# A change to a kernel

A Trainium2 kernel in raw Bass. Each change is traced through the code before it is run; then its result is given, and at the end why.

## The inputs

From the reference program:

~~~python
kernel_name = 'mk_adj_resnorm_d1_adj_r2_fb550d'
_drawn_inputs = setup_inputs
def setup_inputs(seed: int=0):
    np.random.seed(seed)
    _w = jnp.asarray
    def _rec_inputs():
        import jax
        import jax.numpy as jnp
        _gk = jax.random.key(seed)
        x = 7.22e-05 + 1 * jax.random.normal(jax.random.fold_in(_gk, 1), (2048, 512), jnp.float32)
        _w = (1.0 + jnp.arange(2048, dtype=jnp.float32)) ** (-0.5)
        _w = _w / _w.mean()
        _pij = jnp.clip(0.000976562 * _w[:, None] * _w[None, :], 0.0, 1.0)
        _a = jax.random.uniform(jax.random.fold_in(_gk, 2), (2048, 2048)) < _pij
        _a = jnp.logical_or(_a, jnp.swapaxes(_a, -1, -2))
        _a = jnp.logical_or(_a, jnp.eye(2048, dtype=bool))
        _af = _a.astype(jnp.float32)
        _d = jnp.maximum(_af.sum(-1), 1.0) ** (-0.5)
        _af = _af * _d[..., :, None] * _d[..., None, :]
        adj = _af
        return (x, adj)
    x, adj = _rec_inputs()
    def _L0_gnn_setup():
        import jax, jax.numpy as jnp
        import numpy as np
        N = 4096
        D = 512
        def adjacent_mat(adj):
            adj = adj + jnp.eye(adj.shape[0], dtype=adj.dtype)
            deg = jnp.sum(adj, axis=1)
            dinv = jnp.where(deg > 0, deg ** (-0.5), 0.0).astype(adj.dtype)
            return dinv[:, None] * adj * dinv[None, :]
        key = jax.random.key(seed)
        k1, k2 = jax.random.split(key)
        x = jax.random.normal(k1, (N, D), dtype=jnp.float32)
        Coefficient2 = 1e-08 * jnp.ones((N, N), dtype=jnp.float32)
        A = jax.random.uniform(k2, (N, N), dtype=jnp.float32)
        return {'x': x, 'Coefficient2': Coefficient2, 'A': A}
    _L0_gnn_all = _L0_gnn_setup()
    _L0_gnn_in = {k: v for k, v in _L0_gnn_all.items() if k in ()}
    del _L0_gnn_all
    return {'x': x, 'adj': adj}
def setup_inputs(seed=0):
    import zlib
    import numpy as np
    out = dict(_drawn_inputs(seed))
    spreads = {}
    factors = {}
    for name, (base, spread) in spreads.items():
        noise = np.random.default_rng([zlib.crc32(name.encode()), seed]).standard_normal(out[name].shape)
        drawn = base * np.exp(spread * noise) if base else spread * noise
        out[name] = jnp.asarray(drawn.astype(out[name].dtype))
    for name, factor in factors.items():
        out[name] = (out[name] * factor).astype(out[name].dtype)
    return out
~~~

## The kernel

This version passes the check below. Parts that the changes do not touch are left out, as marked.

~~~python
def build(nc, x, adj, out):
    from contextlib import ExitStack
    import concourse.bass as bass
    from concourse import mybir
    F32, F32R = mybir.dt.float32, mybir.dt.float32r
    ALU = mybir.AluOpType
    ACT = mybir.ActivationFunctionType
    AXIS = mybir.AxisListType
    P = 128
    N, D = x.shape
    NB = N // P
    G = 4
    NR = NB - G
    CB = 4
    NC = NB // CB
    S = 32
    NS = P // S
    SLOTS = 6
    KEPT = 4
    HALVED = 5
    FIRST_LOW = [5, 6, 8]
    F = 4
    PANEL = NB * P * F
    LOT = G * P * F
    EPS = 1e-5
    TINY = 1e-30
    REST = [4, 5, 6, 7, 8, 1, 9, 2, 10, 3, 11]
    H = D // 2
    HK = NB // 2
    PAIRS = NB // 2
    KK = [4, 5, 6, 7, 0, 1, 2, 3]
    EARLY_TURNS = {NB - 4: 1, NB - 3: 1, NB - 2: 1}
    ON_FLY = 5
    B11, T1, T2, T3, T4, B21, B22 = range(7)
    TURNED = [m for i in range(PAIRS) for m in (i, i + HK)]
    HALVES = [2, 3, 2, 2, 2, 3, 3, 3, 1]
    LATE = 26
    PRODUCTS = [("a11", B11), ("s1", T1), ("s2", T2), ("s4", B22), ("s3", T3), ("a12", B21), ("a22", T4)]
    RING = 4
# ... lines 40 to 44 left out
    scratch = nc.dram_tensor("turned_rows", [NB, 2, P, CB, 2 * P], F32, kind="Internal").ap()
    scratch_tiles = scratch.rearrange("m e (s b) t g -> m e t b s g", b=S)
    ctx = ExitStack()
    with ctx:
        place = [1152]
        def at(name, shape, dt, offset):
            return nc.alloc_sbuf_tensor_at(name, shape, dt, offset=offset)
        def room(size):
            offset = place[0]
            place[0] += -(-size // 32) * 32
            return offset
        def sb(name, shape, dt):
            size = F
            for n in shape[1:]:
                size *= n
            return at(name, shape, dt, room(size))
        def sem(name):
            return ctx.enter_context(nc.semaphore(name))
# ... lines 63 to 68 left out
        store_lo = at("store_lo", [P, NB, NR - 1, P], F32R, store_at)
# ... lines 70 to 73 left out
        col_acc = sb("col_acc", [P, NB - 1, P], F32)
        c0_at = room(PANEL)
        c0 = at("c0", [P, NB, P], F32, c0_at)
        c0_lo = at("c0_lo", [P, NB, P], F32R, c0_at)
        lots_at = room(KEPT * 2 * LOT)
        lots_s, lots_r = [[at(f"lots_{name}{j}", [P, n, 2, G, P], dt, where) for j, (n, where) in
                           enumerate(((KEPT, lots_at), (SLOTS - KEPT, w_hi_at + PANEL)))]
                          for name, dt in (("s", F32), ("r", F32R))]
        SLOT = HK * P * F
        strips_late = at("strips_late", [P, NS, 2, P], F32, w_hi_at)
        turned_late = at("turned_late", [P, CB, 2, P], F32, w_hi_at + SLOT)
        strips = [at(f"strips{e}", [P, NS, 2, P], F32, early_at + (1 + e) * SLOT) for e in range(2)]
        turned = [at(f"turned{e}", [P, CB, 2, P], F32, early_at + (3, 0)[e] * SLOT) for e in range(2)]
        zs_at = early_at + 4 * SLOT
        z_top = at("z_top", [P, D], F32, zs_at)[:]
        z_bot = at("z_bot", [P, D], F32, zs_at + D * F)[:]
        ze_at = zs_at + 2 * D * F
        w_next = at("w_next", [P, NB, P], F32R, ze_at)
        Z_PLACE = [2, 3, 4, 1, 0]
        z_early, z_early_r = [at(f"z_early{name}", [P, ON_FLY, 3, CB, P], dt, ze_at)
                              for name, dt in (("", F32), ("_r", F32R))]
        assert ze_at + ON_FLY * 3 * CB * P * F <= place[0]
        def z_part(c, b, n, h, rounded=True):
            if c < ON_FLY and b in (B11, B21, B22):
                q = (B11, B21, B22).index(b)
                of = (z_early_r if rounded else z_early)[:, Z_PLACE[c], q:q + n]
                return of.rearrange("p n (h a) c -> p n h a c", h=2)[:, :, h]
            if c < ON_FLY:
                p, q = REST[c], b - T1
            elif b in (T2, T3, T4):
                p, q = KK[c] + HK, b - T2
            else:
                p, q = KK[c], (B11, T1, B21, B22).index(b)
            of = (store_lo if rounded else store)[:, CB * q:CB * q + CB * n, p - 1]
            return of.rearrange("p (n h a) c -> p n h a c", n=n, h=2)[:, :, h]
        def slot_pair(name, where):
            return at(name, [P, HK, P], F32, where)[:], at(f"{name}_r", [P, HK, P], F32R, where)[:]
        u_hi_at = u_lo_at - NB * D * F
        sides = [
            {"a11": early_at + SLOT, "a21": early_at + 2 * SLOT, "a22": early_at, "s1": early_at + 3 * SLOT,
             "a11_lo": u_hi_at, "a12": u_hi_at + SLOT, "s2": u_hi_at + 2 * SLOT, "s4": u_hi_at + 3 * SLOT},
            {"a11": u_hi_at + 4 * SLOT, "a21": u_hi_at + 5 * SLOT, "a22": u_hi_at + 6 * SLOT,
             "s1": u_hi_at + 7 * SLOT, "a11_lo": u_lo_at + 4 * SLOT, "a12": u_lo_at + 5 * SLOT,
             "s2": u_lo_at + 6 * SLOT, "s4": u_lo_at + 7 * SLOT}]
        side_f, side_r = [], []
        for e, of in enumerate(sides):
            pairs = {name: slot_pair(f"{name}_{e}", where) for name, where in of.items()}
            side_f.append({name: pair[0] for name, pair in pairs.items()})
            side_r.append({name: pair[1] for name, pair in pairs.items()})
            side_f[e]["s3"], side_r[e]["s3"] = pairs["a21"]
        ring = [at(f"ring{r}", [P, HK, P], F32R, where)[:] for r, where in
                enumerate((w_hi_at + PANEL, w_hi_at + PANEL + SLOT, u_lo_at, u_lo_at + SLOT))]
        xy = [at(f"xy{e}", [P, 2, D], F32, u_lo_at + (2 + e) * SLOT) for e in range(2)]
# ... lines 127 to 136 left out
        dinv = sb("dinv", [P, NB], F32)
        dinv_half = sb("dinv_half", [P, NB], F32)
        stats = sb("stats", [P, 2, 6], F32)
        mean_var = sb("mean_var", [P, 2, 2], F32)
        minus_mean = sb("minus_mean", [P, 2], F32)
        var_eps = sb("var_eps", [P, 2], F32)
        rstd = sb("rstd", [P, 2], F32)
        ps = ctx.enter_context(nc.psum_tensor("ps", [P, 8, CB * P], F32))
        acc_last = [ps[:, m] for m in range(G)]
        acc_first = ps[:, G]
        idle = ps[:, G + 1, 0:P]
        csum = ps[:, G + 1]
        tp = [ps[:, n].rearrange("p (b c) -> p b c", c=P) for n in (G + 2, G + 3)]
        parked = [ps[:, m].rearrange("p (b c) -> p b c", c=P) for m in range(G)]
        acc_rest = [ps[:, G + 3], csum, ps[:, G + 2]]
        acc_x = [ps[:, 0, 0:H], ps[:, 1, 0:H]]
        acc_y, acc_z = ps[:, 2, 0:H], ps[:, 3, 0:H]
        s_const = sem("constants_made")
        s_ident = sem("ident_made")
        s_in = [sem(f"step_loaded{k}") for k in range(NB)]
        s_half = [sem(f"step_half_loaded{k}") for k in range(1, HALVED)]
        s_tail = [sem(f"row_tail_loaded{k}") for k in range(1, HALVED)]
        s_in0 = [sem(f"step0_part_loaded{h}") for h in range(3)]
        s_tm0 = sem("row0_mirrored_in_psum")
        s_x = [sem(f"x_loaded{k}") for k in range(NB)]
        s_tc = sem("cols_transposed")
        s_add = sem("row_chunk_added")
        s_c0 = sem("col0_chunk_stored")
        s_d0 = sem("col0_diag_added")
        s_diag = sem("store_diag_added")
        s_diagl = sem("lot_diag_added")
        s_tm = sem("row_mirrored_in_psum")
# ... lines 169 to 195 left out
        s_kept = [sem(f"turned_stored{e}") for e in range(2)]
        s_zt = sem("z_top_made")
        s_zb = sem("z_bottom_made")
        s_zd = sem("z_difference_made")
        s_zh = sem("z_hi_ready")
        s_zl = sem("z_lo_ready")
        s_u8 = sem("first_u_tiles_done")
        s_raw = {name: [sem(f"{name}_loaded{e}") for e in range(2)] for name in ("a11", "a12", "a21", "a22")}
        s_sum = sem("sum_made")
        s_s3 = sem("third_sum_made")
        s_hi2 = sem("hi2_ready")
        s_lo2 = sem("lo2_ready")
        s_mm2 = sem("product_done")
        s_x2 = [sem(f"x2_loaded{e}") for e in range(2)]
        s_c = sem("product_added")
        s_stat = sem("stats_made")
        s_var = sem("var_made")
        s_mean = sem("minus_mean_made")
        s_veps = sem("var_eps_made")
        s_rstd = sem("rstd_made")
        s_sub = sem("mean_subtracted")
        s_y = sem("y_normalised")
        s_out = [sem(f"out_stored{e}") for e in range(2)]
        block = ctx.enter_context(nc.Block())
        def slot_of(k):
            return KEPT + k if k < SLOTS - KEPT else k % KEPT
        def lot(k, lots, part):
            j = slot_of(k)
            return lots[0][:, j, part] if j < KEPT else lots[1][:, j - KEPT, part]
        def lot_sum(k):
            return lot(k, lots_s, 0)
        def lot_lo(k):
            return lot(k, lots_r, 0)
        def lot_hi(k):
            return lot(k, lots_r, 1)
        def row(k, b0, b1):
            if b1 == 1:
                return c0[:, 0:1]
            if b0 >= NR:
                return lot_sum(k)[:, b0 - NR:b1 - NR]
            return store[:, k, b0 - 1:b1 - 1]
        def col(k, b0, b1):
            if k == NB - 2:
                return col_slots[2][:, NB - 5:NB - 4]
            return c0[:, b0:b1] if k == 0 else col_slots[(k - 1) % 3][:, b0 - k - 1:b1 - k - 1]
        def chunks_of(k):
            if k == 0:
                return [(0, 1), (1, 5), (5, 9), (9, NR), (NR, NB)]
            return [(b, min(b + CB, NR)) for b in range(k, NR, CB)] + [(max(k, NR), NB)]
        def chunk_at(k):
            return sum(len(chunks_of(j)) for j in range(k))
        def mirrors_of(k):
            parts = [(i, max(b0, k + 1), b1) for i, (b0, b1) in enumerate(chunks_of(k)) if b1 > k + 1]
            return parts[-1:] + parts[:-1]
        def mirror_at(k):
            return sum(len(mirrors_of(j)) for j in range(1, min(k, NR)))
        MIRRORS = mirror_at(NR)
        FIRST = chunks_of(0)[1:]
        FIRST = [(0, FIRST[0][1])] + FIRST[1:]
        def first_group(k):
            return next(n for n, (b0, b1) in enumerate(FIRST) if b0 <= k < b1)
        def near_chunk(k):
            return chunk_at(k) + next(i for i, (b0, b1) in enumerate(chunks_of(k)) if b0 <= k + 1 < b1) + 1
        def last_part(k):
            return (max(k + 2, NR), NB) if k + 2 < NB else None
        def main_part(k):
            return (k + 2, NR) if k + 2 < NR else None
        def last_parts(k):
            return sum(last_part(j) is not None for j in range(k))
        def main_parts(k):
            return sum(main_part(j) is not None for j in range(k))
        def done_by(k):
            if k < 1 or k >= NR:
                return (G + 1) * max(k, 0)
            return (G + 1) * k - (2 if k < 3 else 3 if k < 8 else G + 1)
        def bank_of(k, i):
            return i % 2 if k < 2 else 0
        def hi_of(n):
            return w_next if n == 1 else w_hi[:, (n + 1) % 2 if n == 0 else n % 2]
        def parts_after(n):
            if n < ON_FLY:
                return n, True, True
            c = ON_FLY + (n - ON_FLY) // 2
            return c, (n - ON_FLY) % 2 == 0, (n - ON_FLY) % 2 == 1
        def source_of(m):
            if m >= NR:
                return acc_last[m - NR]
            return acc_first if m == 0 else acc_rest[REST.index(m) % 3]
        def strips_of(h):
            return strips[h % 2] if h < LATE else strips_late
        def turned_of(h):
            return turned[h % 2] if h < LATE else turned_late
        SUMS = ["s1", "s2", "s4"]
        def low_of(j):
            i, (name, _) = j // 7, PRODUCTS[j % 7]
            return side_r[i % 2]["a11_lo" if name == "a11" else name]
        def raw_of(j):
            i, (name, _) = j // 7, PRODUCTS[j % 7]
            return side_f[i % 2][name]
        LAST = 7 * PAIRS
        @block.sync
        def _(sp):
            def load_first():
                for h, (b0, b1) in enumerate(((1, 5), (5, NR), (NR, NB))):
                    sp.dma_start(c0[:, b0:b1], a_cols[0, :, b0:b1]).then_inc(s_in0[h], 16)
                    if h == 0:
                        sp.dma_start(c0[:, 0:1], a_rows[0, :, 0:1]).then_inc(s_in0[h], 16)
                    sp.dma_start(row(0, b0, b1), a_rows[0, :, b0:b1]).then_inc(s_in0[h], 16)
                sp.dma_start(u_x[:, 0], x_rows[0]).then_inc(s_x[0], 16)
            def load_step(k):
                early = s_half[k - 1] if k < HALVED else s_in[k]
                if k < HALVED:
                    sp.dma_start(row(k, k, k + CB), a_rows[k, :, k:k + CB]).then_inc(early, 16)
                elif k < NR:
                    sp.dma_start(store[:, k, k - 1:NR - 1], a_rows[k, :, k:NR]).then_inc(early, 16)
                if k < NB - 1:
# ... lines 312 to 315 left out
                    if k < HALVED:
                        sp.dma_start(row(k, k + CB, NR), a_rows[k, :, k + CB:NR]).then_inc(s_tail[k - 1], 16)
                    if b < NB:
                        sp.dma_start(col(k, b, NB), a_cols[k, :, b:NB]).then_inc(s_in[k], 16)
# ... lines 320 to 324 left out
            def load_strips(h):
                m, e = TURNED[h // 2], h % 2
                for s in (0, 2, 1, 3):
                    sp.dma_start(strips_of(h)[S * s:S * s + S].rearrange("p u g c -> p u (g c)"),
                                 a_strips[m, e, s]).then_inc(s_strip[e], 16)
            def keep_turned(h):
                m, e = TURNED[h // 2], h % 2
                sp.wait_ge(s_turn, 2 * h + 2)
                sp.dma_start(scratch[m, e], turned_of(h).rearrange("p t g c -> p t (g c)")).then_inc(s_kept[e], 16)
            def load_side(i, name):
                e, (row2, half) = i % 2, (int(name[1]) - 1, int(name[2]) - 1)
                done = {"a11": 1, "a12": 6, "a21": 5, "a22": 7}[name]
                if i >= 2:
                    sp.wait_ge(s_mm2, 7 * (i - 2) + done)
                    if name == "a11":
                        sp.wait_ge(s_s3, i - 1)
                for t in range(CB):
                    sp.dma_start(side_f[e][name][S * t:S * t + S].rearrange("p (s g) c -> p s (g c)", s=NS),
                                 scratch_tiles[i + HK * row2, half, t]).then_inc(s_raw[name][e], 16)
            def load_x(i):
                e = i % 2
                if i >= 2:
                    sp.wait_ge(s_out[e], 32 * (i // 2))
                for r in range(2):
                    sp.dma_start(xy[e][:, r], x_rows[i + HK * r]).then_inc(s_x2[e], 16)
            def store_out(i, r):
                sp.wait_ge(s_y, 2 * i + r + 1)
                sp.dma_start(out_rows[i + HK * r], xy[i % 2][:, r]).then_inc(s_out[i % 2], 16)
            load_first()
            for k in range(1, NB):
# ... lines 355 to 398 left out
        def _(pool):
# ... lines 400 to 408 left out
            def accumulate(k, b0, b1, signal):
                nc.gpsimd.tensor_tensor(col_acc[:, b0 - 1:b1 - 1], col_acc[:, b0 - 1:b1 - 1], row(k, b0, b1),
                                        ALU.add).then_inc(signal, 1)
            def invert_root(k):
                pool.wait_ge(s_safe, k + 1)
                nc.gpsimd.tensor_tensor(deg_pow[:, k:k + 1], deg_safe[:, k:k + 1], mhalf[:],
                                        ALU.pow).then_inc(s_pow, 1)
                pool.wait_ge(s_pow, k + 1)
                pool.wait_ge(s_pos, k + 1)
                nc.gpsimd.tensor_tensor(dinv[:, k:k + 1], deg_pow[:, k:k + 1], deg_pos[:, k:k + 1],
                                        ALU.mult).then_inc(s_dinv, 1)
            for k in range(NB):
                invert_root(k)
                if k >= 1 and main_part(k):
                    pool.wait_ge(s_ul, k + 1)
                    pool.wait_ge(s_wlo, k + 1)
                    accumulate(k, *main_part(k), s_cb)
                if k + 1 < NB - 1:
                    pool.wait_ge(s_add, near_chunk(k + 1))
                    pool.wait_ge(s_ca, last_parts(k + 1))
                    pool.wait_ge(s_cb, main_parts(k + 1))
                    pool.wait_ge(s_near, k + 1)
                    accumulate(k + 1, k + 2, k + 3, s_near)
                if 1 <= k < NR:
                    diag = store[:, k, k - 1]
                    nc.gpsimd.tensor_tensor(diag, diag, ident2[:], ALU.add).then_inc(s_diag, 1)
            def z_difference(c, out_, a, b, op):
                nc.gpsimd.tensor_tensor(z_part(c, out_, 1, 1, False)[:, 0], a, b, op).then_inc(s_zd, 1)
            def half_of(z, h):
                return z[:, h * H:h * H + H].rearrange("p (a c) -> p a c", c=P)
            def rest_low(n):
                tiles = slice(NB - CB, NB)
                pool.wait_ge(s_hi, NC * n + NC)
                nc.gpsimd.tensor_tensor(store_lo[:, tiles, REST[n] - 1], store[:, tiles, REST[n] - 1],
                                        hi_of(n)[:, tiles], ALU.subtract).then_inc(s_lop, 1)
            def third_sum(i):
                f = side_f[i % 2]
                pool.wait_ge(s_sum, 3 * i + 2)
                nc.gpsimd.tensor_tensor(f["s3"], f["a11"], f["a21"], ALU.subtract).then_inc(s_s3, 1)
            pool.wait_ge(s_cb, main_parts(NB))
            pool.wait_ge(s_near, NB - 1)
            rest_low(1)
            rest_low(2)
            for n in range(len(REST)):
# ... lines 453 to 455 left out
                if top:
                    pool.wait_ge(s_zt, c + 1)
                    z_difference(c, T1, half_of(z_top, 1), half_of(z_top, 0), ALU.subtract)
                if bottom:
                    pool.wait_ge(s_zb, c + 1)
                    z_difference(c, T3, half_of(z_bot, 1), half_of(z_top, 1), ALU.subtract)
                    pool.wait_ge(s_zd, 4 * c + 2)
                    z_difference(c, T2, z_part(c, T3, 1, 1, False)[:, 0], half_of(z_top, 0), ALU.add)
                    pool.wait_ge(s_zd, 4 * c + 3)
                    z_difference(c, T4, half_of(z_bot, 0), z_part(c, T2, 1, 1, False)[:, 0], ALU.subtract)
                if n == 0:
                    rest_low(3)
                elif 2 <= n < len(REST) - 2:
                    rest_low(n + 2)
            def rstd_of(q):
                j = q % 2
                if q < 2 * PAIRS - 2:
                    pool.wait_ge(s_var, q + 1)
                    nc.gpsimd.tensor_scalar(minus_mean[:, j:j + 1], mean_var[:, j, 0:1], -1.0, None,
                                            ALU.mult).then_inc(s_mean, 1)
                    nc.gpsimd.tensor_scalar(var_eps[:, j:j + 1], mean_var[:, j, 1:2], EPS, None,
                                            ALU.add).then_inc(s_veps, 1)
                pool.wait_ge(s_veps, q + 1)
                nc.gpsimd.tensor_tensor(rstd[:, j:j + 1], var_eps[:, j:j + 1], mhalf[:], ALU.pow).then_inc(s_rstd, 1)
            for i in range(PAIRS):
                if i + 1 < PAIRS:
                    third_sum(i + 1)
                for r in range(2):
                    rstd_of(2 * i + r)
        @block.tensor
        def _(pe):
            def passes(out_, hi, lo, mov_hi, mov_lo, first, last, onto=False):
                nc.tensor.matmul(out_, hi, mov_hi, start=first, stop=False, skip_group_check=onto)
                nc.tensor.matmul(out_, hi, mov_lo, start=False, stop=False, skip_group_check=onto)
                return nc.tensor.matmul(out_, lo, mov_hi, start=False, stop=last, skip_group_check=onto)
            def keep_busy(n):
                for _ in range(n):
                    nc.tensor.transpose(idle, ident[:], ident[:])
            def first_step():
                for i, (b0, b1) in enumerate(chunks_of(0)):
                    if i == 2:
                        keep_busy(19)
                    if i in (0, 2, 4):
                        pe.wait_ge(s_in0[i // 2], 48 if i == 0 else 32)
                    if i >= 2:
                        pe.wait_ge(s_add, i - 1)
                    for b in range(b0, b1):
                        last = nc.tensor.transpose(tp[i % 2][:, b - b0], c0[:, b], ident[:])
                    last.then_inc(s_tc, 1)
                    if i >= 2:
                        mirror_first(i - 1)
                mirror_first(NC)
            def mirror_first(i):
                b0, b1 = chunks_of(0)[i]
                pe.wait_ge(s_add, i + 1)
                for b in range(b0, b1):
                    last = nc.tensor.transpose(parked[i - 1][:, b - b0], row(0, b, b + 1)[:, 0], ident[:])
                last.then_inc(s_tm0, 1)
            def transpose_cols(k, i, b0, b1):
                pe.wait_ge(s_add, chunk_at(k) + i - (k == 1 and i > 0))
                if k > NR + 1:
                    pe.wait_ge(s_mlo, k - 1 - NR)
                for b in range(b0, b1):
                    src = row(k, b, b + 1) if b == k else col(k, b, b + 1)
                    last = nc.tensor.transpose(tp[bank_of(k, i)][:, b - b0], src[:, 0], ident[:])
                last.then_inc(s_tc, 1)
            def mirror(k, n, i, b0, b1):
                pe.wait_ge(s_add, chunk_at(k) + i + 1)
                if n:
                    pe.wait_ge(s_mir, n)
                for b in range(b0, b1):
                    last = nc.tensor.transpose(tp[1][:, b - b0], row(k, b, b + 1)[:, 0], ident[:])
                last.then_inc(s_tm, 1)
            def mirror_corner(k):
                pe.wait_ge(s_diagl, k - NR + 1)
                pe.wait_ge(s_add, chunk_at(k + 2))
                for b in range(k + 1, NB):
                    last = nc.tensor.transpose(tp[0][:, b - k - 1], row(k, b, b + 1)[:, 0], ident[:])
                last.then_inc(s_tm, 1)
            def col_sums(k):
                pe.wait_ge(s_near, k)
                pe.wait_ge(s_deg, k)
                nc.tensor.matmul(csum[:, k:k + 1], col_acc[:, k - 1], ones[:], start=True, stop=True).then_inc(s_ones, 1)
            def multiply_unit(k, m):
                if m == 0:
# ... lines 541 to 554 left out
            def multiply_rest(n, tiles):
                p = REST[n]
                for t in tiles:
                    if n == 0 and t == 0:
                        pe.wait_ge(s_mir, MIRRORS)
                    if t % CB == 0:
                        if n >= 1 and t == NB - CB:
                            pe.wait_ge(s_lop, n)
                        else:
                            pe.wait_ge(s_lo, NC * n + t // CB + 1 - max(n - 1, 0))
                    last = passes(acc_rest[n % 3], hi_of(n)[:, t], store_lo[:, t, p - 1], u_hi[:, t], u_lo[:, t],
                                  t == 0, t == NB - 1)
                    if n == len(REST) - 1 and t == HK - 1:
                        last.then_inc(s_u8, 1)
                if t == NB - 1:
                    last.then_inc(s_mm, 1)
            pe.wait_ge(s_ident, 2)
            keep_busy(20)
# ... lines 573 to 613 left out
                    pe.wait_ge(s_mlo, G - 1)
                elif n > 2:
                    c, top, _ = parts_after(n - 3)
                    if REST[n - 3] < HK:
                        pe.wait_ge(s_zt, c + 1)
                    else:
                        pe.wait_ge(s_zb, c + 1)
                multiply_rest(n, range(NB))
            def multiply2(i, s):
                j, (_, b) = 7 * i + s, PRODUCTS[s]
                acc = (acc_x[i % 2], acc_z, acc_x[i % 2], acc_z, acc_x[i % 2], acc_y, acc_x[i % 2])[s]
                seen = (7 * (i - 1), 7 * (i - 1) + 4, 7 * i + 1, 7 * i + 2, 7 * i + 3, 7 * (i - 1) + 6, 7 * i + 5)[s]
                pe.wait_ge(s_lo2, j + 1)
                if seen > 0:
                    pe.wait_ge(s_c, seen)
                hi, lo = ring[j % RING], low_of(j)
                for c in range(HK):
                    if i == 0 and c == HK - 1:
                        pe.wait_ge(s_zl, 4 * c + (1 if b == B11 else 2 if b == T1 else 3 if b in (B21, B22) else 4))
                    last = passes(acc, hi[:, KK[c]], lo[:, KK[c]], z_part(c, b, 1, 0)[:, 0], z_part(c, b, 1, 1)[:, 0],
                                  s in (0, 1, 5) and c == 0, c == HK - 1, s in (2, 3, 4, 6))
                last.then_inc(s_mm2, 1)
            pe.wait_ge(s_zl, 4 * HK - 4)
            for i in range(PAIRS):
                for s in range(7):
                    multiply2(i, s)
        @block.scalar
        def _(act):
            def lot_high(k):
                if k < NR:
                    act.wait_ge(s_add, chunk_at(k + 1))
                else:
                    act.wait_ge(s_diagl, k - NR + 1)
                b = max(k, NR) - NR
                nc.scalar.activation(lot_hi(k)[:, b:G], lot_sum(k)[:, b:G], ACT.Copy).then_inc(s_whi, 1)
            def store_mirrors(k, n0, n1):
                for n, (i, b0, b1) in list(enumerate(mirrors_of(k)))[n0:n1]:
                    act.wait_ge(s_tm, mirror_at(k) + n + 1)
                    nc.scalar.activation(store[:, b0:b1, k - 1], tp[1][:, 0:b1 - b0], ACT.Copy).then_inc(s_mir, 1)
            def corner_high(k):
                act.wait_ge(s_tm, MIRRORS + k - NR + 1)
                act.wait_ge(s_prod, NB - KEPT)
                j = slot_of(k + 1)
                nc.scalar.activation(lots_r[0][:, j:j + NB - 1 - k, 1, k - NR], tp[0][:, 0:NB - 1 - k],
                                     ACT.Copy).then_inc(s_mhi, 1)
            def store_first(n):
                act.wait_ge(s_tm0, n + 1)
                b0, b1 = chunks_of(0)[n + 1]
                nc.scalar.activation(c0[:, b0:b1], parked[n][:, 0:b1 - b0], ACT.Copy).then_inc(s_c0, 1)
            def first_sum(b0, b1, signal):
                nc.scalar.activation(col_acc[:, b0 - 1:b1 - 1], row(0, b0, b1), ACT.Copy).then_inc(signal, 1)
            def first_high(n):
                act.wait_ge(s_c0, n + 1)
                if n == 0:
                    act.wait_ge(s_d0, 1)
                b0, b1 = FIRST[n]
                nc.scalar.activation(w_hi[:, 0, b0:b1], c0[:, b0:b1], ACT.Copy).then_inc(s_p0hi, 1)
            def u_high(k):
                act.wait_ge(s_x[k], 16)
                act.wait_ge(s_dinv, k + 1)
                nc.scalar.activation(u_hi[:, k], u_x[:, k], ACT.Copy, scale=dinv[:, k:k + 1]).then_inc(s_uh, 1)
            def rest_high(n, cs=range(NC)):
                if n == 0:
# ... lines 677 to 682 left out
                else:
                    act.wait_ge(s_mm, n - 1 if n > 3 else 1)
                act.wait_ge(s_mir, mirror_at(REST[0] + 1) if n == 0 else MIRRORS)
                act.wait_ge(s_diag, REST[0] if n == 0 else NR - 1)
                for c in cs:
                    nc.scalar.activation(hi_of(n)[:, CB * c:CB * c + CB], store[:, CB * c:CB * c + CB, REST[n] - 1],
                                         ACT.Copy).then_inc(s_hi, 1)
            def z_made(c, m, z, signal):
                if c > 0:
                    act.wait_ge(s_zd, 4 * c)
                    act.wait_ge(s_zl, 4 * c - 1)
                nc.scalar.activation(z, source_of(m), ACT.Copy, scale=dinv_half[:, m:m + 1]).then_inc(signal, 1)
            def z_high(c, b, n, src):
                nc.scalar.activation(z_part(c, b, n, 0), src, ACT.Copy).then_inc(s_zh, 1)
            def blocks(z, n):
                return z[:, 0:n * H].rearrange("p (n a c) -> p n a c", n=n, c=P)
# ... lines 699 to 715 left out
            def side_high(j):
                i, name = j // 7, PRODUCTS[j % 7][0]
                if j >= RING:
                    act.wait_ge(s_mm2, j - RING + 1)
                elif j < 2:
                    act.wait_ge(s_mm, len(REST) - 1)
                else:
                    act.wait_ge(s_u8, 1)
                if name in SUMS:
                    act.wait_ge(s_sum, 3 * i + SUMS.index(name) + 1)
                elif name == "s3":
                    act.wait_ge(s_s3, i + 1)
                else:
                    act.wait_ge(s_raw[name][i % 2], 64 * (i // 2 + 1))
                nc.scalar.activation(ring[j % RING], raw_of(j), ACT.Copy).then_inc(s_hi2, 1)
            def normalise(q):
                j, y = q % 2, xy[q // 2 % 2][:, q % 2]
                act.wait_ge(s_mean, q + 1)
                nc.scalar.activation(y, y, ACT.Identity, bias=minus_mean[:, j:j + 1]).then_inc(s_sub, 1)
                act.wait_ge(s_sub, q + 1)
                act.wait_ge(s_rstd, q + 1)
                nc.scalar.activation(y, y, ACT.Copy, scale=rstd[:, j:j + 1]).then_inc(s_y, 1)
            for k in range(NB):
                if 1 <= k - 1 < NR:
                    store_mirrors(k - 1, 0, 1)
                if 2 <= k <= NR:
                    u_high(k - 1)
                if 1 <= k - 1 < NR:
                    store_mirrors(k - 1, 1, NC)
                if k > NR:
                    corner_high(k - 1)
# ... lines 747 to 767 left out
            z_after(1)
            for n in range(2, len(REST) - 2):
                rest_high(n + 2)
                z_after(n)
            z_after(len(REST) - 2)
            side_high(0)
            side_high(1)
            side_high(2)
            act.wait_ge(s_mm, len(REST))
            z_made(HK - 1, NB - 1 - G, z_bot, s_zb)
            act.wait_ge(s_zb, HK)
            z_high(HK - 1, B21, 2, blocks(z_bot, 2))
            side_high(3)
            act.wait_ge(s_zd, 4 * HK)
            z_high(HK - 1, T2, 3, z_part(HK - 1, T2, 3, 1, False))
            for j in range(RING, LAST):
                side_high(j)
                if j % 7 == 3 and j > 7:
                    normalise(2 * (j // 7) - 2)
                if j % 7 == 4 and j > 7:
                    normalise(2 * (j // 7) - 1)
        @block.vector
        def _(dve):
            def add_chunk(k, i, b0, b1):
                dve.wait_ge(s_tc, chunk_at(k) + i + 1)
                if 1 <= k < HALVED and i == 1:
                    dve.wait_ge(s_tail[k - 1], 16)
                w = row(k, b0, b1)
                bank = tp[bank_of(k, i)]
                nc.vector.scalar_tensor_tensor(w, bank[:, 0:b1 - b0], 1.0, w, ALU.mult, ALU.add,
                                               accum_out=part_sum[:, k, i:i + 1]).then_inc(s_add, 1)
            def degrees(k):
                n = len(chunks_of(k))
                dve.wait_ge(s_add, chunk_at(k + 1))
                if n > 1:
                    nc.vector.tensor_reduce(row_sum[:, k:k + 1], part_sum[:, k, 0:n], AXIS.X, ALU.add).then_inc(s_rsum, 1)
                else:
                    nc.vector.tensor_scalar(row_sum[:, k:k + 1], part_sum[:, k, 0:1], 1.0, None, ALU.mult).then_inc(s_rsum, 1)
                dve.wait_ge(s_rsum, k + 1)
                if k == 0:
                    nc.vector.tensor_scalar(deg[:, 0:1], row_sum[:, 0:1], 0.5, None, ALU.mult).then_inc(s_deg, 1)
                else:
                    dve.wait_ge(s_ones, k)
# ... lines 811 to 813 left out
                nc.vector.tensor_scalar(deg_safe[:, k:k + 1], deg[:, k:k + 1], 1.0, TINY, ALU.add,
                                        ALU.max).then_inc(s_safe, 1)
                nc.vector.tensor_scalar(deg_pos[:, k:k + 1], deg[:, k:k + 1], -1.0, None, ALU.is_gt).then_inc(s_pos, 1)
            def sum_lot(k):
                b0, b1 = last_part(k)
                nc.vector.tensor_tensor(col_acc[:, b0 - 1:b1 - 1], col_acc[:, b0 - 1:b1 - 1], row(k, b0, b1),
                                        ALU.add).then_inc(s_ca, 1)
            def first_low(n):
                dve.wait_ge(s_p0hi, n + 1)
                b0, b1 = FIRST[n]
                nc.vector.tensor_tensor(c0_lo[:, b0:b1], c0[:, b0:b1], w_hi[:, 0, b0:b1], ALU.subtract).then_inc(s_p0lo, 1)
            def lot_low(k):
                dve.wait_ge(s_whi, k + 1)
                dve.wait_ge(s_ca, last_parts(k + 1))
                if k + 1 >= NR:
                    dve.wait_ge(s_near, min(k + 1, NB - 1))
                if k == 0:
                    dve.wait_ge(s_tm0, NC)
# ... lines 832 to 838 left out
            def corner_low(k):
                dve.wait_ge(s_mhi, k - NR + 1)
                j = slot_of(k + 1)
                slots = slice(j, j + NB - 1 - k)
                nc.vector.tensor_tensor(lots_r[0][:, slots, 0, k - NR], tp[0][:, 0:NB - 1 - k],
                                        lots_r[0][:, slots, 1, k - NR], ALU.subtract).then_inc(s_mlo, 1)
            def u_low(k):
                dve.wait_ge(s_uh, k + 1)
                nc.vector.scalar_tensor_tensor(u_lo[:, k], u_x[:, k], dinv[:, k:k + 1], u_hi[:, k],
                                               ALU.mult, ALU.subtract).then_inc(s_ul, 1)
            def rest_low(n, cs=range(NC - 1)):
                dve.wait_ge(s_cb, main_parts(REST[0] if n == 0 else NB))
                dve.wait_ge(s_near, REST[0] if n == 0 else NB - 1)
                for c in cs:
                    dve.wait_ge(s_hi, NC * n + c + 1)
                    tiles = slice(CB * c, CB * c + CB)
                    nc.vector.tensor_tensor(store_lo[:, tiles, REST[n] - 1], store[:, tiles, REST[n] - 1],
                                            hi_of(n)[:, tiles], ALU.subtract).then_inc(s_lo, 1)
            def z_low(c, b, n, src):
                nc.vector.tensor_tensor(z_part(c, b, n, 1), src, z_part(c, b, n, 0), ALU.subtract).then_inc(s_zl, 1)
            def blocks(z, n):
                return z[:, 0:n * H].rearrange("p (n a c) -> p n a c", n=n, c=P)
            def z_after(n):
                c, top, bottom = parts_after(n)
                if top:
                    dve.wait_ge(s_zh, 4 * c + 1)
                    z_low(c, B11, 1, blocks(z_top, 1))
                    dve.wait_ge(s_zh, 4 * c + 2)
                    z_low(c, T1, 1, z_part(c, T1, 1, 1, False))
                if bottom:
                    dve.wait_ge(s_zh, 4 * c + 3)
                    z_low(c, B21, 2, blocks(z_bot, 2))
                    dve.wait_ge(s_zh, 4 * c + 4)
                    z_low(c, T2, 3, z_part(c, T2, 3, 1, False))
            def turn(h):
                e = h % 2
                dve.wait_ge(s_strip[e], 64 * (h // 2 + 1))
                if h > LATE:
                    dve.wait_ge(s_kept[1 - e], 16 * ((h - 1) // 2 + 1))
                elif h >= 2:
                    dve.wait_ge(s_kept[e], 16 * (h // 2))
                for g in range(2):
                    nc.vector.transpose(turned_of(h)[:, :, g].rearrange("p t (q u) -> p u t q", u=NS),
                                        strips_of(h)[:, :, g].rearrange("p u (t b) -> p u t b", b=S)).then_inc(s_turn, 1)
            turns = list(range(2 * NB))
            def turn_some(n):
                for _ in range(n):
                    turn(turns.pop(0))
            dve.wait_ge(s_ident, 2)
            for k in range(NB):
# ... lines 889 to 911 left out
                if k >= NR:
                    diag = lot_sum(k)[:, k - NR]
                    nc.vector.tensor_tensor(diag, diag, ident2[:], ALU.add).then_inc(s_diagl, 1)
                if k > NR:
                    corner_low(k - 1)
# ... lines 917 to 927 left out
            lot_low(NB - 1)
            nc.vector.tensor_scalar(dinv_half[:], dinv[:], 0.5, None, ALU.mult).then_inc(s_dhalf, 1)
            rest_low(1)
            turn_some(2)
# ... lines 932 to 941 left out
            def side_sum(i, n):
                f, e, name = side_f[i % 2], i % 2, SUMS[n]
                loaded = 64 * (i // 2 + 1)
                if name == "s1":
                    dve.wait_ge(s_raw["a21"][e], loaded)
                    dve.wait_ge(s_raw["a22"][e], loaded)
                    if i >= 2:
                        dve.wait_ge(s_mm2, 7 * (i - 2) + 2)
                    a, b, op = f["a21"], f["a22"], ALU.add
                elif name == "s2":
                    dve.wait_ge(s_raw["a11"][e], loaded)
                    if i >= 2:
                        dve.wait_ge(s_mm2, 7 * (i - 2) + 3)
                    a, b, op = f["s1"], f["a11"], ALU.subtract
                else:
                    dve.wait_ge(s_raw["a12"][e], loaded)
                    if i >= 2:
                        dve.wait_ge(s_mm2, 7 * (i - 2) + 4)
                    a, b, op = f["a12"], f["s2"], ALU.subtract
                if n > 0:
                    dve.wait_ge(s_sum, 3 * i + n)
                nc.vector.tensor_tensor(f[name], a, b, op).then_inc(s_sum, 1)
            def side_low(j):
                if j < LAST:
                    dve.wait_ge(s_hi2, j + 1)
                    if j % 7 == 0 and j >= 14:
                        dve.wait_ge(s_mm2, j - 13)
                    nc.vector.tensor_tensor(low_of(j), raw_of(j), ring[j % RING], ALU.subtract).then_inc(s_lo2, 1)
            def add_product(i, s):
                e, j = i % 2, 7 * i + s
                r, h = ((0, 0), (1, 1), (0, 1), (0, 1), (1, 1), (0, 0), (1, 0))[s]
                acc = (acc_x[e], acc_z, acc_x[e], acc_z, acc_x[e], acc_y, acc_x[e])[s]
                if s == 0:
                    dve.wait_ge(s_x2[e], 32 * (i // 2 + 1))
                before = {3: 3, 4: 2, 5: 1}.get(s)
                if before:
                    dve.wait_ge(s_c, 7 * i + before)
                dve.wait_ge(s_mm2, j + 1)
                y = xy[e][:, r, h * H:h * H + H]
                nc.vector.tensor_tensor(y, acc, y, ALU.add).then_inc(s_c, 1)
            def statistics(q):
                i, r = q // 2, q % 2
                dve.wait_ge(s_c, 7 * i + (6 if r == 0 else 7))
                nc.vector.bn_stats(stats[:, r], xy[i % 2][:, r]).then_inc(s_stat, 1)
                if q >= 2:
                    dve.wait_ge(s_rstd, q - 1)
                    dve.wait_ge(s_mean, q - 1)
                dve.wait_ge(s_stat, q + 1)
                nc.vector.bn_aggr(mean_var[:, r], stats[:, r]).then_inc(s_var, 1)
            def normalise(q):
                i, r = q // 2, q % 2
                y = xy[i % 2][:, r]
                dve.wait_ge(s_var, q + 1)
                if q >= 2:
                    dve.wait_ge(s_y, q - 1)
                nc.vector.tensor_scalar(var_eps[:, r:r + 1], mean_var[:, r, 1:2], EPS, None, ALU.add).then_inc(s_veps, 1)
                dve.wait_ge(s_rstd, q + 1)
                nc.vector.tensor_scalar(y, y, mean_var[:, r, 0:1], rstd[:, r:r + 1], ALU.subtract, ALU.mult).then_inc(s_y, 1)
            z_after(len(REST) - 2)
            side_sum(0, 0)
# ... lines 1002 to 1006 left out
            side_low(2)
            dve.wait_ge(s_zh, 4 * HK - 1)
            z_low(HK - 1, B21, 2, blocks(z_bot, 2))
            side_low(3)
            dve.wait_ge(s_zh, 4 * HK)
            z_low(HK - 1, T2, 3, z_part(HK - 1, T2, 3, 1, False))
            for i in range(PAIRS):
# ... lines 1014 to 1024 left out
def kernel(x, adj):
    import numpy as np
    import concourse.bacc as bacc
    from concourse import mybir
    from concourse.bass_utils import run_bass_kernel_spmd
    nc = bacc.Bacc("TRN2", target_bir_lowering=False, num_devices=1, dynamic_dma_scratch_size=1024)
    arrays = {"x": np.ascontiguousarray(x), "adj": np.ascontiguousarray(adj)}
    aps = [nc.dram_tensor(n, a.shape, mybir.dt.float32, kind="ExternalInput").ap() for n, a in arrays.items()]
    out = nc.dram_tensor("out", arrays["x"].shape, mybir.dt.float32, kind="ExternalOutput").ap()
    build(nc, *aps, out)
    return run_bass_kernel_spmd(nc, [arrays], core_ids=[0]).results[0]["out"]
~~~

## The check

Each version is built for the chip and then run in the instruction-level simulator with its race detector on. The run must end, and the outputs must be finite and agree with the reference within bounds. A version can fail by a data race, a semaphore race, a deadlock, NaN or inf, wrong values, a read of memory that it has not written, or a refusal by the build. The simulator fills memory that was never written with NaN and refuses most reads of bytes that still belong to an earlier tile.

## Change 1, to the kernel above

~~~diff
--- before.py
+++ after.py
@@ -86,6 +86,7 @@
         turned = [at(f"turned{e}", [P, CB, 2, P], F32, early_at + (3, 0)[e] * SLOT) for e in range(2)]
         zs_at = early_at + 4 * SLOT
         z_top = at("z_top", [P, D], F32, zs_at)[:]
+        cross = at("cross", [P, 4, H], F32, zs_at)
         z_bot = at("z_bot", [P, D], F32, zs_at + D * F)[:]
         ze_at = zs_at + 2 * D * F
         w_next = at("w_next", [P, NB, P], F32R, ze_at)
@@ -106,6 +107,16 @@
                 p, q = KK[c], (B11, T1, B21, B22).index(b)
             of = (store_lo if rounded else store)[:, CB * q:CB * q + CB * n, p - 1]
             return of.rearrange("p (n h a) c -> p n h a c", n=n, h=2)[:, :, h]
+        def z_both(c, b):
+            if c < ON_FLY and b in (B11, B21, B22):
+                return z_early_r[:, Z_PLACE[c], (B11, B21, B22).index(b)]
+            if c < ON_FLY:
+                p, q = REST[c], b - T1
+            elif b in (T2, T3, T4):
+                p, q = KK[c] + HK, b - T2
+            else:
+                p, q = KK[c], (B11, T1, B21, B22).index(b)
+            return store_lo[:, CB * q:CB * q + CB, p - 1]
         def slot_pair(name, where):
             return at(name, [P, HK, P], F32, where)[:], at(f"{name}_r", [P, HK, P], F32R, where)[:]
         u_hi_at = u_lo_at - NB * D * F
@@ -149,8 +160,8 @@
         tp = [ps[:, n].rearrange("p (b c) -> p b c", c=P) for n in (G + 2, G + 3)]
         parked = [ps[:, m].rearrange("p (b c) -> p b c", c=P) for m in range(G)]
         acc_rest = [ps[:, G + 3], csum, ps[:, G + 2]]
-        acc_x = [ps[:, 0, 0:H], ps[:, 1, 0:H]]
-        acc_y, acc_z = ps[:, 2, 0:H], ps[:, 3, 0:H]
+        acc_x = [ps[:, 0], ps[:, 1]]
+        acc_y, acc_z = ps[:, 2], ps[:, 3]
         s_const = sem("constants_made")
         s_ident = sem("ident_made")
         s_in = [sem(f"step_loaded{k}") for k in range(NB)]
@@ -208,6 +219,8 @@
         s_mm2 = sem("product_done")
         s_x2 = [sem(f"x2_loaded{e}") for e in range(2)]
         s_c = sem("product_added")
+        s_cp = sem("cross_part_copied")
+        s_cx = sem("cross_part_added")
         s_stat = sem("stats_made")
         s_var = sem("var_made")
         s_mean = sem("minus_mean_made")
@@ -293,6 +306,7 @@
             i, (name, _) = j // 7, PRODUCTS[j % 7]
             return side_f[i % 2][name]
         LAST = 7 * PAIRS
+        PLACES = ((0, 0), (1, 1), (0, 1), (0, 1), (1, 1), (0, 0), (1, 0))
         @block.sync
         def _(sp):
             def load_first():
@@ -477,11 +491,27 @@
                                             ALU.add).then_inc(s_veps, 1)
                 pool.wait_ge(s_veps, q + 1)
                 nc.gpsimd.tensor_tensor(rstd[:, j:j + 1], var_eps[:, j:j + 1], mhalf[:], ALU.pow).then_inc(s_rstd, 1)
+            def add_cross(i, s):
+                e, j = i % 2, 7 * i + s
+                r, h = PLACES[s]
+                kept = LAST - 3 if j == LAST - 1 else j
+                pool.wait_ge(s_cp, kept + 1)
+                pool.wait_ge(s_c, kept + 1)
+                pool.wait_ge(s_x2[e], 32 * (i // 2 + 1))
+                y = xy[e][:, r, h * H:h * H + H]
+                nc.gpsimd.tensor_tensor(y, cross[:, kept % 4], y, ALU.add).then_inc(s_cx, 1)
             for i in range(PAIRS):
+                add_cross(i, 0)
+                if i > 0:
+                    rstd_of(2 * i - 1)
+                for s in range(1, 3):
+                    add_cross(i, s)
                 if i + 1 < PAIRS:
                     third_sum(i + 1)
-                for r in range(2):
-                    rstd_of(2 * i + r)
+                for s in (3, 4, 5, 6) if i < PAIRS - 1 else (3, 4, 6, 5):
+                    add_cross(i, s)
+                rstd_of(2 * i)
+            rstd_of(2 * PAIRS - 1)
         @block.tensor
         def _(pe):
             def passes(out_, hi, lo, mov_hi, mov_lo, first, last, onto=False):
@@ -626,12 +656,24 @@
                 pe.wait_ge(s_lo2, j + 1)
                 if seen > 0:
                     pe.wait_ge(s_c, seen)
+                    pe.wait_ge(s_cp, seen)
                 hi, lo = ring[j % RING], low_of(j)
+                onto = s in (2, 3, 4, 6)
                 for c in range(HK):
                     if i == 0 and c == HK - 1:
                         pe.wait_ge(s_zl, 4 * c + (1 if b == B11 else 2 if b == T1 else 3 if b in (B21, B22) else 4))
-                    last = passes(acc, hi[:, KK[c]], lo[:, KK[c]], z_part(c, b, 1, 0)[:, 0], z_part(c, b, 1, 1)[:, 0],
-                                  s in (0, 1, 5) and c == 0, c == HK - 1, s in (2, 3, 4, 6))
+                    if j == LAST - 1:
+                        last = passes(acc[:, 0:H], hi[:, KK[c]], lo[:, KK[c]], z_part(c, b, 1, 0)[:, 0],
+                                      z_part(c, b, 1, 1)[:, 0], False, c == HK - 1, True)
+                        continue
+                    if c > 0:
+                        nc.tensor.matmul(acc[:, 0:H], lo[:, KK[c]], z_part(c, b, 1, 0)[:, 0], start=False, stop=False,
+                                         skip_group_check=True)
+                    last = nc.tensor.matmul(acc, hi[:, KK[c]], z_both(c, b), start=not onto and c == 0,
+                                            stop=c == HK - 1, skip_group_check=onto)
+                    if c == 0:
+                        nc.tensor.matmul(acc[:, 0:H], lo[:, KK[c]], z_part(c, b, 1, 0)[:, 0], start=False, stop=False,
+                                         skip_group_check=True)
                 last.then_inc(s_mm2, 1)
             pe.wait_ge(s_zl, 4 * HK - 4)
             for i in range(PAIRS):
@@ -728,6 +770,15 @@
                 else:
                     act.wait_ge(s_raw[name][i % 2], 64 * (i // 2 + 1))
                 nc.scalar.activation(ring[j % RING], raw_of(j), ACT.Copy).then_inc(s_hi2, 1)
+            def keep_cross(i, s):
+                j = 7 * i + s
+                if j >= 4:
+                    act.wait_ge(s_cx, j - 3)
+                elif j == 0:
+                    act.wait_ge(s_zl, 4 * HK)
+                act.wait_ge(s_c, j + 1)
+                acc = (acc_x[i % 2], acc_z, acc_x[i % 2], acc_z, acc_x[i % 2], acc_y, acc_x[i % 2])[s]
+                nc.scalar.activation(cross[:, j % 4], acc[:, H:D], ACT.Copy).then_inc(s_cp, 1)
             def normalise(q):
                 j, y = q % 2, xy[q // 2 % 2][:, q % 2]
                 act.wait_ge(s_mean, q + 1)
@@ -780,7 +831,10 @@
             side_high(3)
             act.wait_ge(s_zd, 4 * HK)
             z_high(HK - 1, T2, 3, z_part(HK - 1, T2, 3, 1, False))
-            for j in range(RING, LAST):
+            for j in range(RING, LAST + RING - 1):
+                keep_cross((j - RING) // 7, (j - RING) % 7)
+                if j >= LAST:
+                    continue
                 side_high(j)
                 if j % 7 == 3 and j > 7:
                     normalise(2 * (j // 7) - 2)
@@ -969,19 +1023,22 @@
                     nc.vector.tensor_tensor(low_of(j), raw_of(j), ring[j % RING], ALU.subtract).then_inc(s_lo2, 1)
             def add_product(i, s):
                 e, j = i % 2, 7 * i + s
-                r, h = ((0, 0), (1, 1), (0, 1), (0, 1), (1, 1), (0, 0), (1, 0))[s]
+                r, h = PLACES[s]
                 acc = (acc_x[e], acc_z, acc_x[e], acc_z, acc_x[e], acc_y, acc_x[e])[s]
                 if s == 0:
                     dve.wait_ge(s_x2[e], 32 * (i // 2 + 1))
                 before = {3: 3, 4: 2, 5: 1}.get(s)
                 if before:
-                    dve.wait_ge(s_c, 7 * i + before)
+                    dve.wait_ge(s_cx, 7 * i + before)
+                if j == LAST - 1:
+                    dve.wait_ge(s_cx, LAST - 1)
                 dve.wait_ge(s_mm2, j + 1)
                 y = xy[e][:, r, h * H:h * H + H]
-                nc.vector.tensor_tensor(y, acc, y, ALU.add).then_inc(s_c, 1)
+                nc.vector.tensor_tensor(y, acc[:, 0:H], y, ALU.add).then_inc(s_c, 1)
             def statistics(q):
                 i, r = q // 2, q % 2
                 dve.wait_ge(s_c, 7 * i + (6 if r == 0 else 7))
+                dve.wait_ge(s_cx, 7 * i + (7 if r == 1 or i == PAIRS - 1 else 6))
                 nc.vector.bn_stats(stats[:, r], xy[i % 2][:, r]).then_inc(s_stat, 1)
                 if q >= 2:
                     dve.wait_ge(s_rstd, q - 1)
~~~

### Trace

1. Hunks in order.
- `cross` [P,4,H] F32 at `zs_at`.
- `z_both(c, b)` names the rounded high and low halves as one operand.
- `acc_x`, `acc_y`, `acc_z` widen to whole banks 0-3.
- Semaphores `s_cp`, `s_cx` are added, and `PLACES` is hoisted.
- Pool gets `add_cross`, and `rstd_of` and `third_sum` move.
- PE issues one 512-column matmul plus one of H columns per tile, and waits on `s_cp`.
- ACT gets `keep_cross`, called before `side_high(j)`.
- DVE waits on `s_cx` and reads `acc[:, 0:H]`; `statistics` waits on `s_cx` too.

2. Space and aliasing of `cross`. It takes 4*256*4 = 4096 bytes, exactly `z_top` plus `z_bot` (2*512*4). `w_next`/`z_early` start at `zs_at + 2*D*F`, so they are untouched, and the sides in the early area end at `early_at + 4*SLOT`. The last readers of z are DVE's `z_low`, Pool's `z_difference` and ACT's `z_high`. Before the first copy ACT waits `s_zd >= 32` and `keep_cross(0)` waits `s_zl >= 32`. Four low increments for each of 8 c give 32, the last one. Each low waits for its high copy. Copies 1-3 follow on ACT behind that wait. Closed.

3. Does `z_both` name the right bytes? `z_part` splits CB*n tiles as (n h a), so h=0 is tiles 0-1 and h=1 is tiles 2-3 of a group of four. `z_both` takes those four, [P,4,128]. For c=5, B22: KK[5]=1, q=3, tiles 12-15, row 0; `z_part` agrees. For c=7, T4: p=11, q=2, row 10 of 11. For c=0, B21: `Z_PLACE[0]`=2, q=1, in `z_early_r`. All are F32R, matching the F32R stationary. The output is 512 fp32, one bank, the limit that the Trainium skill's PSUM page gives. The waits at c=7 in pair 0 (29, 30, 31, 32) follow the low of each part, so both halves are written.

4. Accumulation. For s=0, 1, 5 the first matmul at c=0 is the full one with start. By the Trainium skill's PSUM page it clears the whole bank's bits and writes all 512 columns. The H-column matmul then adds onto set bits. For c>0 the H-column one comes first and the full one last, so `s_mm2` rides on the last-issued matmul; the TensorE page says matmuls complete in program order. For s=2, 3, 4, 6 nothing starts, so both halves add to the sums left by 0, 1, 2, 4. The H-column matmuls inside an open group carry `skip_group_check=True`.

5. Last product, j=55. It uses `passes` into 0:H with start False, so hi×lo joins the main half. The cross half then owed is the one left after s=4, j=53. `kept = LAST - 3` = 53, slot 1. ACT's loop runs to j=58, copying 0..54, so 55 is never copied. Slot 1 would next be overwritten by 57, which does not exist. The sum is complete.

6. PSUM collisions. DVE reads bank 0:H, then `keep_cross` waits `s_c >= j+1` before ACT reads H:D, so those two never meet. PE reuse: s=2 waits `s_cp >= 7i+1`, s=3 7i+2, s=4 7i+3, s=6 7i+5, s=1 7(i-1)+4, s=5 7(i-1)+6, s=0 7(i-1), which covers pair i-2 on the same `acc_x`. For j=55 it is 54, so copy 53 is done. In pair 0 the values 0, -3 and -1 mean first use; the old full-bank owners were already bound by the z waits. Closed.

7. `cross` ring. `keep_cross(j)` waits `s_cx >= j-3`: j=4 waits 1, the reader of slot 0. j=54 waits 51, reader 50. The swap (3,4,6,5) affects only counts 55 and 56. Pool waits `s_cp >= kept+1`.

8. Races on `xy`. (0,0): product 0, cross 0, product 5 (waits `s_cx` 7i+1), cross 5. (1,1): product 1, cross 1, product 4 (waits 7i+2), cross 4. (0,1): product 2, cross 2, product 3 (waits 7i+3), cross 3. (1,0): product 6, then cross 6. In pair 7 cross 6 goes first as count 55, and product 55 waits 55. Statistics of row 0 wait 7i+6, or 56 in pair 7, where cross 5 is the last increment; row 1 waits 7i+7. Pool waits for the x loads by full multiples of 32.

9. Can Pool's new order deadlock? The order of `rstd_of` stays 0, 1, 2, ..., 15. ACT `normalise(0)` at j=10 needs `rstd_of(0)`, which needs cross 6, copied by `keep_cross(6)` at the head of j=10. `normalise(1)` at j=11 needs cross 7, copied at the head of j=11. A middle trip, i=3: `normalise(4)` at j=24 needs cross 20, copied at j=24; `normalise(5)` at 25 needs cross 21, copied at 25. At the end `rstd_of(14)` follows count 56, which needs only products up to 54 and 53's copy; `rstd_of(15)` follows it.

10. `third_sum(i+1)` now stands behind cross 7i+2. It needs `s_sum >= 3i+5`, from DVE. Its consumer, `side_high` of 7i+11, needs nothing beyond cross 7i+3. If DVE ran `statistics(2i)` before `side_sum(i+1, 1)`, a cycle would form; the loop's placement (1014-1024) is left out.

11. ACT against DVE: `side_high(j)` now follows `keep_cross(j-4)`, which needs `s_c >= j-3`. So DVE must run `add_product` of j-4 before `side_low(j)`. The calls are in the left-out lines. Both already wait on the same product, and `side_low` additionally on ACT's copy, so adding first is the natural order, though not shown. `statistics(2i-1)` had to precede `side_low(7i+5)` already, because `normalise(2i-1)` stands before `side_high(7i+5)` on ACT; that puts it before `add_product(i,3)`, the first one needing Pool past `rstd_of(2i-1)`.

12. Operands. Pool's adds read `cross` and `xy`, both SBUF F32. ACT reads PSUM and writes SBUF. Both are legal.

13. Weighing. No printed line shows a fault. The riskiest new access is ACT's write of `cross` over z, closed by `act.wait_ge(s_zl, 4 * HK)`. ACT's bank reads are closed by `act.wait_ge(s_c, j + 1)` against DVE's reads and by `pe.wait_ge(s_cp, seen)` against PE's next write. The remaining risk is a cycle through the unseen DVE loop. A pass is the forecast.

Verdict before the run: it passes the check (chance of passing: 82 in 100).

### Result

The version passed the check. It also gave the right result on a Trainium2 chip.

## Why change 1 passed

A near version failed with a data race:

~~~text
PsumBankConflict: PSUM bank conflict (core 0): Activation READ(ps) and the earlier DVE READ(ps) both use PSUM bank 0, partitions 0-31, and nothing orders them: the earlier instruction is DVE instruction #289 and engine Activation is only synchronized with DVE instructions through #288.
Prior Instruction I-5099 : DVE TensorTensor wait:S[product_done]>=1 out=[dt.float32@xy0_113_set:[[1024, 128], [1, 256]]] in=[dt.float32@ps_set:[[4096, 128], [1, 256]], dt.float32@xy0_113_set:[[1024, 128], [1, 256]]] op=AluOpType.add  update:S[product_added]++1
[cut]
~~~

From that version to this one:

~~~diff
--- before.py
+++ after.py
@@ -495,11 +495,10 @@
                 e, j = i % 2, 7 * i + s
                 r, h = PLACES[s]
-                pool.wait_ge(s_cp, j + 1)
-                if j < LAST - 1:
-                    pool.wait_ge(s_c, j + 1)
-                else:
-                    pool.wait_ge(s_x2[e], 32 * (i // 2 + 1))
+                kept = LAST - 3 if j == LAST - 1 else j
+                pool.wait_ge(s_cp, kept + 1)
+                pool.wait_ge(s_c, kept + 1)
+                pool.wait_ge(s_x2[e], 32 * (i // 2 + 1))
                 y = xy[e][:, r, h * H:h * H + H]
-                nc.gpsimd.tensor_tensor(y, cross[:, j % 4], y, ALU.add).then_inc(s_cx, 1)
+                nc.gpsimd.tensor_tensor(y, cross[:, kept % 4], y, ALU.add).then_inc(s_cx, 1)
             for i in range(PAIRS):
                 add_cross(i, 0)
@@ -510,5 +509,5 @@
                 if i + 1 < PAIRS:
                     third_sum(i + 1)
-                for s in range(3, 7):
+                for s in (3, 4, 5, 6) if i < PAIRS - 1 else (3, 4, 6, 5):
                     add_cross(i, s)
                 rstd_of(2 * i)
@@ -778,5 +777,5 @@
                 elif j == 0:
                     act.wait_ge(s_zl, 4 * HK)
-                act.wait_ge(s_mm2, min(j + 1, LAST - 1))
+                act.wait_ge(s_c, j + 1)
                 acc = (acc_x[i % 2], acc_z, acc_x[i % 2], acc_z, acc_x[i % 2], acc_y, acc_x[i % 2])[s]
                 nc.scalar.activation(cross[:, j % 4], acc[:, H:D], ACT.Copy).then_inc(s_cp, 1)
@@ -833,5 +832,5 @@
             act.wait_ge(s_zd, 4 * HK)
             z_high(HK - 1, T2, 3, z_part(HK - 1, T2, 3, 1, False))
-            for j in range(RING, LAST + RING):
+            for j in range(RING, LAST + RING - 1):
                 keep_cross((j - RING) // 7, (j - RING) % 7)
                 if j >= LAST:
~~~

The easiest place to break is two engines reading one PSUM bank. DVE's `add_product` reads `acc[:, 0:H]` and ACT's `keep_cross` reads `acc[:, H:D]`, both in bank 0 for product 0. `act.wait_ge(s_c, j + 1)` orders them: ACT starts only after DVE's add has raised `s_c`.

The near version had `act.wait_ge(s_mm2, min(j + 1, LAST - 1))` there. Both readers then waited for the product, and neither waited for the other's read. Its message names that pair: Activation READ against the DVE TensorTensor I-5099, which waits `S[product_done]>=1` and updates `S[product_added]`. ACT was synchronised only through DVE instruction #288, one short of #289.

The deciding rule comes from the message, and the Trainium skill's PSUM page agrees: two engines in one bank and quadrant collide, reads against reads and disjoint columns included. The later write by TensorE is held by `pe.wait_ge(s_cp, seen)` beside `pe.wait_ge(s_c, seen)`. On a chip the page predicts wrong data or error 1004 for an actual overlap; the near version on a chip: not run.

The trace in hindsight. The forecast was right. Step 6 decided it: `s_c >= j+1` keeps DVE's and ACT's reads of a bank apart.

Step 6, "In pair 0 the values 0, -3 and -1", is false: `7 * (i - 1)` gives -7 for s=0. Step 9, "needs only products up to 54 and 53's copy", is false: cross 5 of pair 7 is j=54 and needs copy 54, `s_cp` at 55. Step 10, "needs nothing beyond cross 7i+3", is false: `normalise(2i)` stands ahead on ACT at j=7i+10 and needs `rstd_of(2i)`, behind cross 7i+6.

Steps 10 and 11 rested on the left-out DVE loop; the placement before `add_product(i,3)` was a guess. The pass settles their deadlock doubts.

To carry over. When a change lets a second engine read another part of a PSUM bank, check that its waits cover the first reader's read and not only the producer's write, and that the next writer of the bank waits for both readers.
